# A change to a kernel

A Trainium2 kernel in raw Bass. Each change is traced through the code before it is run; then its result is given, and at the end why.

## The inputs

The reference program's inputs, by name, type and shape:

~~~text
x: float32 [6250, 96]
src: int32 [100000]
dst: int32 [100000]
edge_attr_4: float32 [100000, 4]
L0_gnn_W: float32 [96, 96]
L0_gnn_b: float32 [96]
L1_gnn_W_node: float32 [96, 96]
L1_gnn_b_node: float32 [96]
L1_gnn_g_node: float32 [96]
L1_gnn_beta_node: float32 [96]
L1_gnn_W_edge: float32 [4, 96]
L1_gnn_b_edge: float32 [96]
L1_gnn_g_edge: float32 [96]
L1_gnn_beta_edge: float32 [96]
L1_gnn_W_msg: float32 [288, 96]
L1_gnn_b_msg: float32 [96]
L1_gnn_g_msg: float32 [96]
L1_gnn_beta_msg: float32 [96]
L2_gnn_Wl1: float32 [96, 96]
L2_gnn_bl1: float32 [96]
L2_gnn_Wr1: float32 [96, 96]
L2_gnn_Wl2: float32 [96, 96]
L2_gnn_bl2: float32 [96]
L2_gnn_Wr2: float32 [96, 96]
L3_gnn_W1l: float32 [96, 96]
L3_gnn_b1: float32 [96]
L3_gnn_W1r: float32 [96, 96]
L3_gnn_W2l: float32 [96, 96]
L3_gnn_b2: float32 [96]
L3_gnn_W2r: float32 [96, 96]
~~~

## The kernel

This version passes the check below. Parts that the changes do not touch are left out, as marked.

~~~python
import math
from contextlib import ExitStack
import numpy as np
import concourse.bass as bass
from concourse import mybir
P = 128
F = 96
CH = 4
TE = CH * P
RING = 4
GT = 7
GC = GT * P
EDGE_DIM = 4
MSG_EPS = 1e-7
# ... lines 15 to 20 stand in the diff
SOFT, MESSAGE, MEAN = range(3)
PASSES = [SOFT, MESSAGE, MEAN, MEAN, MEAN, MEAN]
def edge_tiles(n_edges):
# ... lines 24 to 26 left out
def wait(eng, semaphore, value):
    if not (isinstance(value, int) and value <= 0):
        eng.wait_ge(semaphore, value)
class Chain:
    def __init__(self, eng, semaphore):
        self.eng, self.semaphore, self.base, self.n = eng, semaphore, 0, 0
    def do(self, instruction):
# ... lines 34 to 40 stand in the diff
    ALU = mybir.AluOpType
    ACT = mybir.ActivationFunctionType
    X = mybir.AxisListType.X
    n_nodes = x_in.shape[0]
    ET = edge_tiles(n_edges)
    EI = ET // RING
    EP = ET * TE
    NT = node_tiles(n_nodes)
    NG = NT // GT
    NP = NT * P
# ... lines 51 to 57 stand in the diff
            return ctx.enter_context(nc.sbuf_tensor(name, shape, t))
        def dram(name, shape, t=f32):
            return nc.dram_tensor(name, shape, t, kind="Internal").ap()
        def sem(name):
            return ctx.enter_context(nc.semaphore(name))
        def ring_sems(name):
            return [sem(f"{name}{s}") for s in range(RING)]
        def sems(suffix, names):
# ... lines 66 to 72 stand in the diff
        sign_dram = dram("sign_dram", [EP], i8)
        soft_sums = dram("soft_sums", [EP, 2 * F])
        sums = dram("sums", [EP, F])
# ... lines 76 to 79 left out
        def node_rows(table, g):
            return table.rearrange("(k p) f -> p k f", p=P)[:, bass.ds(g * GT, GT), :]
        gather_table = [relu_table, src_table, x_table, h_table, x_table, h_table]
        next_table = [None, x_table, h_table, x_table, h_table, None]
        ident = sb("ident", [P, P])
        ones = sb("ones", [P, P])
# ... lines 86 to 98 stand in the diff
        area = sb("area", [P, max(NT * 2 * F, 2 * RING * (TE + CH * F))])
        ends = area[:, 0:NT * 2 * F].rearrange("p (k f) -> p k f", f=2 * F)
        def parts_of(tensor):
            used = [0]
            def part(parts, width):
                used[0] += width
                assert used[0] <= tensor.shape[1], (used[0], tensor.shape)
                return tensor[0:parts, used[0] - width:used[0]]
            return part
        ring = parts_of(area)
        src_rows = ring(P, RING * CH * F).rearrange("p (s c f) -> p s c f", s=RING, c=CH)
        sum_ring = ring(F, RING * TE)
        num_ring = ring(F, RING * TE)
# ... lines 112 to 120 stand in the diff
        soft = parts_of(second)
        max_ring = soft(F, 1 + RING * TE)
        decay = soft(F, 2 * TE).rearrange("p (b e) -> p b e", b=2)
        weight = soft(F, 2 * TE).rearrange("p (b e) -> p b e", b=2)
        weighted = soft(F, 2 * TE).rearrange("p (b e) -> p b e", b=2)
# ... lines 126 to 142 stand in the diff
        mg_sum, mg_sq = sb("mg_sum", [F, ET]), sb("mg_sq", [F, ET])
        nd_sum, nd_sq = sb("nd_sum", [F, NG]), sb("nd_sq", [F, NG])
        mu, var, tmp = sb("mu", [F, 1]), sb("var", [F, 1]), sb("tmp", [F, 1])
# ... lines 146 to 150 left out
        s_row, t_row = sb("s_row", [P, F]), sb("t_row", [P, F])
        eps = sb("eps", [P, 1])
        mean, rstd = sb("mean", [P, GT]), sb("rstd", [P, GT])
        ps = ctx.enter_context(nc.psum_tensor("ps", [P, 8, 512], f32))
        def bank(b, parts=P, width=512):
            return ps[0:parts, b, 0:width]
        def node_major(b):
            return ps[:, b:b + 2, :].rearrange("p b (k n) -> p (b k) n", n=P)
        def feature_major(b):
            return ps[0:F, b:b + 2, :].rearrange("p b n -> p (b n)")[:, 0:GC]
        weights_landed, x_landed = sem("weights_landed"), sem("x_landed")
# ... lines 162 to 186 stand in the diff
                              " nh_kept nh_squared",
                        MEAN: " prepared turned xcopied"}.get(kind, "") + (" floored expd" if p == 4 else ""))
                for p, kind in enumerate(PASSES)]
        def over_tiles(eng, lead, lag=None):
            lead(0, 0)
            for s in range(RING):
                lead((s + 1) // RING, (s + 1) % RING)
                if lag:
                    lag(0, s)
            with eng.Fori(1, EI - 1) as u:
                for s in range(RING):
                    lead(u + (s + 1) // RING, (s + 1) % RING)
                    if lag:
                        lag(u, s)
            for s in range(RING):
                if s + 1 < RING:
                    lead(EI - 1, s + 1)
                if lag:
                    lag(EI - 1, s)
# ... lines 206 to 210 left out
        def over_groups(eng, lead, lag, chain=None, steps=0):
# ... lines 212 to 223 left out
            lag(NG - 1)
        def wait_for_tables(eng, p):
# ... lines 226 to 232 stand in the diff
            pass
        block = ctx.enter_context(nc.Block())
        @block.sync
        def _(sp):
            sp.dma_start(x_sb[:, 0:FULL, :], x_in[0:FULL * P, :].rearrange("(k p) f -> p k f", p=P)).then_inc(x_landed, 16)
            sp.wait_ge(consts_made, 1)
            sp.dma_start(x_sb[0:REST, FULL, :], x_in[FULL * P:n_nodes, :]).then_inc(x_landed, 16)
# ... lines 240 to 246 stand in the diff
                sp.dma_start(row[n][:, :], rows_in[k:k + 1, :]).then_inc(weights_landed, 16)
            for k, n in enumerate(COLUMNS):
# ... lines 249 to 273 stand in the diff
                def store(g):
# ... lines 275 to 282 stand in the diff
                    else:
                        sp.wait_ge(n["normed"], g + 1)
                        if isinstance(g, int) and g == NG - 1:
# ... lines 286 to 289 left out
                            sp.dma_start(out[FULL * P:n_nodes, :], ng[0:REST, FULL - done, :]).then_inc(out_stored, 16)
                        else:
                            sp.dma_start(node_rows_out(g), ng).then_inc(n["stored"], 16)
# ... lines 293 to 295 left out
            sp.wait_ge(node[-1]["stored"], 16 * (NG - (FULL == (NG - 1) * GT)))
            sp.wait_ge(out_stored, 16)
        @block.gpsimd
        def _(pool):
            chain = Chain(pool, pool_step)
# ... lines 301 to 319 stand in the diff
                    use, t = p * EI + u, u * RING + s
                    wait(pool, idx_landed[s], (use + 1) * 16)
                    wait(pool, e["turned"], t - RING + 1)
                    pool.sem_inc(gathers_begun, 1)
                    for c in range(CH):
# ... lines 325 to 338 stand in the diff
                    for k in range(g * GT, (g + 1) * GT):
                        wide = 2 * F if kind == SOFT else F
# ... lines 341 to 385 stand in the diff
                    wait(pe, src_gathered[s], (p * EI + u + 1) * 16 * CH)
                    wait(pe, e["weighed"] if kind == SOFT else e["summed"], t - 1)
                    for c in range(CH):
                        last = nc.tensor.transpose(ps[0:F, s % 2, c * P:(c + 1) * P], src_rows[:, s, c, :], ident[:, :])
                    last.then_inc(e["turned"], 1)
                def score(u, s):
                    t = u * RING + s
                    wait(pe, e["hrelu"], t + 1)
# ... lines 394 to 404 stand in the diff
                    wait(pe, e["summed"], t + 1)
                    wait(pe, e["copied"], t - 1)
                    for r, b in ((sum_ring, 2), (num_ring, 4))[0:2 if kind == SOFT else 1]:
                        for c in range(CH):
                            last = nc.tensor.transpose(ps[:, b + s % 2, c * F:(c + 1) * F],
                                                       r[:, (s * CH + c) * P:(s * CH + c + 1) * P], ident[0:F, 0:F])
                    last.then_inc(e["back"], 1)
# ... lines 412 to 458 left out
                def project_nodes(g):
# ... lines 460 to 467 left out
                    for k in range(GT):
                        last = nc.tensor.matmul(node_major(6)[:, k, 0:F], fx[:, k * P:(k + 1) * P], W["W_src"][:, :],
                                                start=True, stop=True)
                    last.then_inc(n["src_made"], 1)
                    for c, w in ((0, 512), (512, GC - 512)):
                        last = nc.tensor.matmul(feature_major(4)[:, c:c + w], W["W_node"][:, :], fx[:, c:c + w],
# ... lines 474 to 476 left out
                    for k in range(GT):
                        last = nc.tensor.matmul(node_major(6)[:, k, 0:F], fx[:, k * P:(k + 1) * P], W["W_dst"][:, :],
                                                start=True, stop=True)
                    last.then_inc(n["dst_made"], 1)
                def turn_features(g):
                    pe.wait_ge(n["copied"], g + 1)
                    wait(pe, n["normed"], g)
                    for k in range(GT):
                        last = nc.tensor.transpose(node_major(4)[:, k, 0:F], fx[:, k * P:(k + 1) * P], ident[0:F, 0:F])
                    last.then_inc(n["mixed"], 1)
# ... lines 487 to 490 left out
                else:
                    over_groups(pe, turn_nodes, mix)
# ... lines 493 to 499 stand in the diff
            for p, kind in enumerate(PASSES):
                e, n = edge[p], node[p]
# ... lines 502 to 504 left out
                def relu_and_stats(o, i, bias, total, squares, t, v, done, squared):
                    wait(act, squared, t)
                    if v < TE:
                        last = nc.scalar.activation(o[:, v:TE], i[:, v:TE], ACT.Relu, bias=bias)
                    if v:
                        last = nc.scalar.activation(o[:, 0:v], i[:, 0:v], ACT.Relu, bias=bias, accum_out=total[:, bass.ds(t, 1)])
# ... lines 511 to 621 left out
        def _(dve):
# ... lines 623 to 629 left out
            v.tensor_scalar(h_sb, x_sb[:, :, :], 0.0, MSG_EPS, ALU.max, ALU.add).then_inc(relu_made, 1)
            dve.wait_ge(seq_landed, 32)
            v.tensor_tensor(flag8[:, 0, :], seq_now, seq_before, ALU.is_equal).then_inc(flag_made, 1)
            dve.wait_ge(flag_made, 1)
# ... lines 634 to 661 stand in the diff
            dve.wait_ge(prefix_summed, 1)
            chain.do(v.tensor_copy(total[:, :], bank(2, P, NT)))
# ... lines 664 to 668 left out
            chain.do(v.tensor_copy(end_i[:, :], end_f[:, :]))
            chain.do(v.tensor_scalar(end_j[:, :], end_i[:, :], P - 1, CH // 2, ALU.bitwise_and, ALU.logical_shift_left))
# ... lines 671 to 677 stand in the diff
                chain.do(v.reduce_sum(var[:, :], squares, axis=X))
                chain.do(v.tensor_scalar(mu[:, :], mu[:, :], 1.0 / count, None, ALU.mult))
                chain.do(v.tensor_tensor(tmp[:, :], mu[:, :], mu[:, :], ALU.mult))
                chain.do(v.scalar_tensor_tensor(var[:, :], var[:, :], 1.0 / count, tmp[:, :], ALU.mult, ALU.subtract))
                v.tensor_scalar(var[:, :], var[:, :], 0.0, None, ALU.max).then_inc(coef_var_made, 1)
                dve.wait_ge(coef_rooted, number)
# ... lines 684 to 687 left out
            for p, kind in enumerate(PASSES):
                e, n = edge[p], node[p]
                wait_for_tables(dve, p)
                def start_from_zero():
                    at = RING * TE - 1
# ... lines 693 to 696 left out
                def last_of(r, s):
                    at = s * TE - 1 if s else RING * TE - 1
# ... lines 699 to 704 stand in the diff
                    wait(dve, flags_landed[s], (p * EI + u + 1) * 16)
                    wait(dve, e["back"], t - RING + 1)
                    wait(dve, e["summed"], t)
                    v.tensor_tensor_scan(out=slot(sum_ring, s), data0=flags[:, s, :],
                                         data1=msg_ring[:, s, :] if kind == MESSAGE else bank(s % 2, F),
                                         initial=last_of(sum_ring, s), op0=ALU.mult, op1=ALU.add).then_inc(e["summed"], 1)
                def running_max(u, s):
                    t, b = u * RING + s, s % 2
                    wait(dve, e["turned"], t + 1)
                    wait(dve, flags_landed[s], (p * EI + u + 1) * 16)
                    if s == 0 and not (isinstance(u, int) and u == 0):
                        v.tensor_copy(max_ring[:, 0:1], max_ring[:, RING * TE:RING * TE + 1]).then_inc(e["wrapped"], 1)
                        dve.wait_ge(e["wrapped"], u)
                    now = max_ring[:, 1 + s * TE:1 + (s + 1) * TE]
# ... lines 719 to 728 stand in the diff
                    t, b = u * RING + s, s % 2
                    dve.wait_ge(e["expd"], t + 1)
                    v.tensor_tensor(weighted[:, b, :], weight[:, b, :], bank(b, F), ALU.mult).then_inc(e["weighed"], 1)
                    wait(dve, e["back"], t - RING + 1)
                    wait(dve, e["summed"], t)
                    v.tensor_tensor_scan(out=slot(sum_ring, s), data0=decay[:, b, :], data1=weight[:, b, :],
                                         initial=last_of(sum_ring, s), op0=ALU.mult, op1=ALU.add)
                    dve.wait_ge(e["weighed"], t + 1)
                    v.tensor_tensor_scan(out=slot(num_ring, s), data0=decay[:, b, :], data1=weighted[:, b, :],
                                         initial=last_of(num_ring, s), op0=ALU.mult, op1=ALU.add).then_inc(e["summed"], 1)
                if kind == MESSAGE:
                    dve.wait_ge(edge[0]["squared"], ET)
                    norm_coefs(1, ef_sum[:, :], ef_sq[:, :], n_edges, col["g_edge"], col["beta_edge"], s_ef, t_ef)
                    v.tensor_scalar(w_ef_scaled[:, :], W["W_ef"][:, :], s_ef[:, :], None, ALU.mult).then_inc(ef_coefs_made, 1)
                    dve.wait_ge(node[0]["nh_squared"], NG)
                    norm_coefs(2, nd_sum[:, :], nd_sq[:, :], n_nodes, col["g_node"], col["beta_node"], s_nd, t_nd)
                    dve.wait_ge(ef_bias_summed, 1)
                    v.tensor_tensor(msg_bias[:, :], bank(2, F, 1), col["b_msg"][:, :], ALU.add).then_inc(msg_bias_made, 1)
# ... lines 747 to 752 stand in the diff
                    dve.wait_ge(e["squared"], ET)
                    norm_coefs(3, mg_sum[:, :], mg_sq[:, :], n_edges, col["g_msg"], col["beta_msg"], s_mg, t_mg)
                    v.tensor_scalar(diag_s[:, :], ident[0:F, 0:F], s_mg[:, :], None, ALU.mult)
                    v.tensor_scalar(diag_t[:, :], ident[0:F, 0:F], t_mg[:, :], None, ALU.mult).then_inc(diags_made, 1)
# ... lines 757 to 778 left out
                def soft_prepare(g):
# ... lines 780 to 786 left out
                    v.tensor_tensor(grp, num_g, of_group(x_sb, g), ALU.add).then_inc(n["prepared"], 1)
                def prepare(g):
                    dve.wait_ge(ends_ready, p * NG + g + 1)
                    wait(dve, n["turned"], g)
                    v.tensor_tensor(grp, ends[:, bass.ds(g * GT, GT), 0:F], every(rdeg, g), ALU.mult)\
                     .then_inc(n["prepared"], 1)
                def add_and_norm(g):
                    dve.wait_ge(n["mixed"], g + 1)
                    wait(dve, n["normed"], g)
                    chain.do(v.tensor_tensor(res, mixed, of_group(x_sb, g), ALU.add))
                    layer_norm(g)
# ... lines 798 to 804 stand in the diff
                    result_free(g)
                    v.tensor_scalar(ng, mixed, 0.0, None, ALU.max).then_inc(n["normed"], 1)
                def elu(g):
# ... lines 808 to 811 left out
                    dve.wait_ge(n["expd"], g + 1)
                    result_free(g)
                    v.scalar_tensor_tensor(ng, sq, -1.0, res, ALU.add, ALU.add).then_inc(n["normed"], 1)
# ... lines 815 to 835 left out
def kernel(**inputs):
# ... lines 837 to 839 left out
    n_edges, ep = a["src"].shape[0], edge_tiles(a["src"].shape[0]) * TE
    def padded(v, fill):
        return np.concatenate([v, np.full((ep - n_edges,), fill, v.dtype)])
    def by_tile(v):
        return np.ascontiguousarray(v.reshape(-1, CH, P).transpose(0, 2, 1))
    w_msg = a["L1_gnn_W_msg"]
    matrices = [a["L0_gnn_W"], a["L1_gnn_W_node"], w_msg[0:F], w_msg[F:2 * F], w_msg[2 * F:3 * F]]
    matrices += [a[n].T for n in ("L2_gnn_Wl1", "L2_gnn_Wr1", "L2_gnn_Wl2", "L2_gnn_Wr2",
# ... lines 848 to 862 stand in the diff
    }
    nc = bacc.Bacc("TRN2", target_bir_lowering=False, num_devices=1)
# ... lines 865 to 868 left out
~~~

## The check

Each version is built for the chip and then run in the instruction-level simulator with its race detector on. The run must end, and the outputs must be finite and agree with the reference within bounds. A version can fail by a data race, a semaphore race, a deadlock, NaN or inf, wrong values, a read of memory that it has not written, or a refusal by the build. The simulator fills memory that was never written with NaN and refuses most reads of bytes that still belong to an earlier tile.

## Change 1, to the kernel above

~~~diff
--- before.py
+++ after.py
@@ -15,6 +15,8 @@
 EPS = 1e-5
 BIG = 1e38
 HC = 8
+PARTS = 3
+AK = PARTS * PARTS * EDGE_DIM
 MATRICES = ["W0", "W_node", "W_src", "W_dst", "W_ef", "W2l1", "W2r1", "W2l2", "W2r2", "W3l1", "W3r1", "W3l2", "W3r2"]
 ROWS = ["b0", "b21", "b22", "b31", "b32"]
 COLUMNS = ["b_node", "g_node", "beta_node", "b_edge", "g_edge", "beta_edge", "b_msg", "g_msg", "beta_msg"]
@@ -34,7 +36,7 @@
         self.n += 1
         instruction.then_inc(self.semaphore, 1)
         self.eng.wait_ge(self.semaphore, self.base + self.n)
-def build(nc, n_edges, x_in, src_in, dst_in, dst_cols_in, dst_seq_in, attr_in, w_edge_in, matrices_in, rows_in,
+def build(nc, n_edges, x_in, src_in, dst_cols_in, dst_before_in, dst_seq_in, attr_in, w_edge_in, matrices_in, rows_in,
           columns_in, out):
     dt = mybir.dt
     f32, i32, i8, bf16 = dt.float32, dt.int32, dt.int8, dt.bfloat16
@@ -51,7 +53,9 @@
     FULL = n_nodes // P
     REST = n_nodes - FULL * P
     SEQ = EP // P
-    HI = SEQ // HC // 2
+    CN = EP // P
+    CB = math.ceil(CN / P)
+    HI = CN // HC // 2
     ctx = ExitStack()
     with ctx:
         def sb(name, shape, t=f32):
@@ -66,7 +70,9 @@
             return {n: sem(f"{n}_{suffix}") for n in names.split()}
         relu_table = dram("relu_table", [NP, F])
         src_table = dram("src_table", [NP, F])
-        dst_table = dram("dst_table", [NP, F])
+        dst_table = dram("dst_table", [NP + P, F])
+        rank_dram = dram("rank_dram", [EP], i8)
+        attr_parts = dram("attr_parts", [AK, EP], bf16)
         x_table = dram("x_table", [NP, F])
         h_table = dram("h_table", [NP, F])
         flag_dram = dram("flag_dram", [EP], i8)
@@ -86,13 +92,16 @@
         W = {n: sb(f"m_{n}", [F, F]) for n in MATRICES}
         row = {n: sb(f"r_{n}", [1, F]) for n in ROWS}
         col = {n: sb(f"c_{n}", [F, 1]) for n in COLUMNS}
-        w_edge = sb("w_edge", [EDGE_DIM, F])
+        w_edge = sb("w_edge", [AK, F])
+        w_edge_parts = sb("w_edge_parts", [AK, F], bf16)
         w_ef_scaled = sb("w_ef_scaled", [F, F])
         x_sb = sb("x_sb", [P, NT, F])
         hidden = sb("hidden", [P, NP])
         h_sb = hidden[:, 0:NT * F].rearrange("p (k f) -> p k f", f=F)
         node_feat = hidden[0:F, :]
         end_row = sb("end_row", [P, NT], i32)
+        dst_row = sb("dst_row", [P, NT], i32)
+        first_rank = sb("first_rank", [1, CN], i32)
         deg, has, rdeg = sb("deg", [P, NT]), sb("has", [P, NT]), sb("rdeg", [P, NT])
         def of_group(t, g):
             return t[:, bass.ds(g * GT, GT)]
@@ -112,9 +121,9 @@
         dst_rows = ring(P, RING * CH * F).rearrange("p (s c f) -> p s c f", s=RING, c=CH)
         out_ring = sb("out_ring", [P, RING, CH, 2 * F])
         idx_src = [sb(f"idx_src{s}", [P, CH], i32) for s in range(RING)]
-        idx_dst = [sb(f"idx_dst{s}", [P, CH], i32) for s in range(RING)]
+        ranks = sb("ranks", [P, RING, TE], i8)
         flags = sb("flags", [F, RING, TE], i8)
-        attr = sb("attr", [EDGE_DIM, RING, TE])
+        attr = sb("attr", [AK, RING, TE], bf16)
         dump = sb("dump", [F, GC])
         relu_dump = sb("relu_dump", [F, TE])
         second = sb("second", [P, 7680])
@@ -126,17 +135,30 @@
         message = parts_of(second)
         h_ring = message(F, 2 * TE).rearrange("p (b e) -> p b e", b=2)
         msg_ring = message(F, RING * TE).rearrange("p (b e) -> p b e", b=RING)
+        rank_hot = message(P, 2 * TE).rearrange("p (b e) -> p b e", b=2)
         nodes = parts_of(second)
         grp, xg, res, sq, ng, dg = [nodes(P, GT * F).rearrange("p (k f) -> p k f", f=F) for _ in range(6)]
         fa, fx = nodes(F, GC), nodes(F, GC)
         first = parts_of(area)
         seq_now, seq_before, seq_int = [first(P, SEQ).bitcast(i32) for _ in range(3)]
-        cols_lo, cols_hi = first(P, SEQ), first(P, SEQ)
-        iota_lo, iota_hi = first(P, P), first(P, NT)
-        tri = first(P, P)
+        before_int, started = first(P, CN).bitcast(i32), first(1, CN)
+        running = sb("running", [1, CN])
+        tri = sb("tri", [P, P])
+        attr_bf = [first(P, EP * EDGE_DIM // P // 2).bitcast(bf16) for _ in range(PARTS)]
+        split = parts_of(second)
+        attr_f, attr_rest = split(P, EP * EDGE_DIM // P), split(P, EP * EDGE_DIM // P)
+        w_rest = sb("w_rest", [AK, F])
+        w_part = [sb(f"w_part{i}", [AK, F], bf16) for i in range(PARTS)]
+        cols_lo, cols_hi = sb("cols_lo", [P, CN], bf16), sb("cols_hi", [P, CN], bf16)
+        starts = sb("starts", [P, CN], bf16)
+        tri_bf, ones_bf = sb("tri_bf", [P, P], bf16), sb("ones_bf", [P, 1], bf16)
+        iota_lo, iota_hi = sb("iota_lo", [P, P, HC], bf16), sb("iota_hi", [P, NT, HC], bf16)
+        iota_p, node_number = sb("iota_p", [P, 1]), sb("node_number", [P, NT])
+        rank8 = sb("rank8", [P, CB, P], i8)
+        others, all_with = sb("others", [P, NT]), sb("all_with", [P, 1])
         flag8 = sb("flag8", [P, 2, SEQ], i8)
-        hot_lo = sb("hot_lo", [P, 2, HC, P], bf16)
-        hot_hi = sb("hot_hi", [P, 2, HC, NT], bf16)
+        hot_lo = sb("hot_lo", [P, 2, P, HC], bf16)
+        hot_hi = sb("hot_hi", [P, 2, NT, HC], bf16)
         end_f, end_i, end_j = sb("end_f", [P, NT]), sb("end_i", [P, NT], i32), sb("end_j", [P, NT], i32)
         total, before = sb("total", [P, NT]), sb("before", [P, NT])
         ef_sum, ef_sq = sb("ef_sum", [F, ET]), sb("ef_sq", [F, ET])
@@ -162,25 +184,31 @@
         cols_landed, seq_landed = sem("cols_landed"), sem("seq_landed")
         pool_step, consts_made = sem("pool_step"), sem("consts_made")
         dve_step = sem("dve_step")
-        flag_made, flag_stored = sem("flag_made"), sem("flag_stored")
+        flag_made = sem("flag_made")
+        attr_in_landed, parts_split = sem("attr_in_landed"), sem("parts_split")
+        setup_stored = sem("setup_stored")
+        SETUP_STORES = 2 + 2 + 2 * PARTS * PARTS + CB
+        ranks_summed, ranks_made = sem("ranks_summed"), sem("ranks_made")
+        starts_made = sem("starts_made")
         hot_made, hot_used, deg_counted, deg_made, prefix_summed = (
             sem("hot_made"), sem("hot_used"), sem("deg_counted"), sem("deg_made"), sem("prefix_summed"))
-        index_made, relu_made, relu_stored = sem("index_made"), sem("relu_made"), sem("relu_stored")
+        index_made, relu_made = sem("index_made"), sem("relu_made")
         ef_coefs_made, ef_bias_summed, msg_bias_made = sem("ef_coefs_made"), sem("ef_bias_summed"), sem("msg_bias_made")
         diags_made, rows_spread = sem("diags_made"), sem("rows_spread")
-        idx_landed, idx_dst_landed, flags_landed = ring_sems("idx_landed"), ring_sems("idx_dst_landed"), ring_sems("flags_landed")
+        idx_landed, flags_landed = ring_sems("idx_landed"), ring_sems("flags_landed")
         attr_landed = ring_sems("attr_landed")
-        src_gathered, dst_gathered = ring_sems("src_gathered"), ring_sems("dst_gathered")
+        src_gathered = ring_sems("src_gathered")
+        window_landed, ranks_landed = ring_sems("window_landed"), ring_sems("ranks_landed")
         sums_stored = ring_sems("sums_stored")
-        ends_landed = [sem(f"ends_landed{g}") for g in range(NG)]
+        ends_landed = [sem(f"ends_landed{b}") for b in range(2)]
         ends_ready = sem("ends_ready")
         var_summed, rooted = sem("var_summed"), sem("rooted")
         coef_var_made, coef_rooted = sem("coef_var_made"), sem("coef_rooted")
         gathers_begun = sem("gathers_begun")
         out_stored = sem("out_stored")
         EDGE = "turned summed back copied"
-        edge = [sems(f"e{p}", EDGE + {SOFT: " hid hrelu squared maxed masked scored expd weighed wrapped",
-                                      MESSAGE: " hid hrelu squared relued"}.get(kind, ""))
+        edge = [sems(f"e{p}", EDGE + {SOFT: " hid hrelu squared maxed scored expd weighed wrapped",
+                                      MESSAGE: " hid hrelu squared relued placed"}.get(kind, ""))
                 for p, kind in enumerate(PASSES)]
         node = [sems(f"n{p}", "copied mixed normed stored" + (" kept" if p < len(PASSES) - 1 else "")
                      + {SOFT: " prepared turned turned2 copied2 src_made src_kept dst_made dst_kept dst_stored nh_made"
@@ -226,7 +254,7 @@
             if p:
                 eng.wait_ge(node[p - 1]["stored"], 16 * NG)
             if PASSES[p] == MESSAGE:
-                eng.wait_ge(node[p - 1]["dst_stored"], 16 * NG)
+                eng.wait_ge(node[p - 1]["dst_stored"], 16 * NT)
         def norms_before(p):
             return NG * {0: 0, 1: 1, 3: 2, 5: 3}[p]
         def nothing(*where):
@@ -240,7 +268,9 @@
             sp.dma_start(seq_now, dst_seq_in[1:1 + EP].rearrange("(p j) -> p j", p=P)).then_inc(seq_landed, 16)
             sp.dma_start(seq_before, dst_seq_in[0:EP].rearrange("(p j) -> p j", p=P)).then_inc(seq_landed, 16)
             sp.dma_start(seq_int, dst_cols_in).then_inc(cols_landed, 16)
-            sp.dma_start(w_edge[:, :], w_edge_in).then_inc(weights_landed, 16)
+            sp.dma_start(before_int, dst_before_in).then_inc(cols_landed, 16)
+            sp.dma_start(w_edge[:, :], w_edge_in).then_inc(attr_in_landed, 16)
+            sp.dma_start(attr_f, attr_in.rearrange("(p j) -> p j", p=P)).then_inc(attr_in_landed, 16)
             for k, n in enumerate(MATRICES):
                 sp.dma_start(W[n][:, :], matrices_in[k, :, :]).then_inc(weights_landed, 16)
             for k, n in enumerate(ROWS):
@@ -249,25 +279,45 @@
                 sp.dma_start(col[n][:, :], columns_in[k, :, :]).then_inc(weights_landed, 16)
             sp.wait_ge(relu_made, 1)
             sp.dma_start(relu_table.rearrange("(k p) f -> p k f", p=P), hidden[:, 0:NT * F].rearrange(
-                "p (k f) -> p k f", f=F)).then_inc(relu_stored, 16)
+                "p (k f) -> p k f", f=F)).then_inc(setup_stored, 16)
+            sp.wait_ge(consts_made, 2)
+            sp.dma_start(dst_table[NP:NP + P, :], s_row[:, :]).then_inc(setup_stored, 16)
             sp.wait_ge(flag_made, 2)
             for d, b in ((flag_dram, 0), (sign_dram, 1)):
-                sp.dma_start(d.rearrange("(p j) -> p j", p=P), flag8[:, b, :]).then_inc(flag_stored, 16)
-            sp.wait_ge(flag_stored, 32)
+                sp.dma_start(d.rearrange("(p j) -> p j", p=P), flag8[:, b, :]).then_inc(setup_stored, 16)
+            sp.wait_ge(ranks_made, 1)
+            for b in range(CB):
+                m = min(P, CN - b * P)
+                sp.dma_start(rank_dram[b * P * P:(b * P + m) * P].rearrange("(c e) -> c e", e=P), rank8[0:m, b, :])\
+                  .then_inc(setup_stored, 16)
+            sp.wait_ge(parts_split, 2)
+            for i in range(PARTS):
+                for j in range(PARTS):
+                    at = (i * PARTS + j) * EDGE_DIM
+                    sp.dma_start(attr_parts[at:at + EDGE_DIM, :].rearrange("a e -> (a e)").rearrange("(p j) -> p j", p=P),
+                                 attr_bf[i]).then_inc(setup_stored, 16)
+                    sp.dma_start(w_edge_parts[at:at + EDGE_DIM, :], w_part[j][at:at + EDGE_DIM, :]).then_inc(setup_stored, 16)
+            sp.wait_ge(setup_stored, 16 * SETUP_STORES)
+            ranks_t = rank_dram.rearrange("(t e) -> t e", e=TE)
             for p, kind in enumerate(PASSES):
                 e, n = edge[p], node[p]
+                if kind == MESSAGE:
+                    wait_for_tables(sp, p)
                 def load(u, s):
                     use, t = p * EI + u, u * RING + s
                     one = bass.ds(t, 1)
                     wait(sp, src_gathered[s], use * 16 * CH)
                     sp.dma_start(idx_src[s][:, :], src_in[one, :, :].rearrange("a p c -> (a p) c")).then_inc(idx_landed[s], 16)
                     if kind == MESSAGE:
-                        wait(sp, dst_gathered[s], u * 16 * CH)
-                        sp.dma_start(idx_dst[s][:, :], dst_in[one, :, :].rearrange("a p c -> (a p) c"))\
-                          .then_inc(idx_dst_landed[s], 16)
+                        wait(sp, e["placed"], t - RING + 1)
+                        sp.dma_start(ranks[:, s, :], ranks_t[one, :].to_broadcast([P, TE])).then_inc(ranks_landed[s], 16)
+                        wait(sp, e["turned"], t - RING + 1)
+                        for c in range(CH):
+                            at = sp.value_load(first_rank[0:1, bass.ds(t * CH + c, 1)], min_val=0, max_val=NP)
+                            sp.dma_start(dst_rows[:, s, c, :], dst_table[bass.ds(at, P), :]).then_inc(window_landed[s], 16)
                     if kind != MEAN:
                         wait(sp, e["hid"], t - RING + 1)
-                        sp.dma_start(attr[:, s, :], attr_in[:, bass.ds(t * TE, TE)]).then_inc(attr_landed[s], 16)
+                        sp.dma_start(attr[:, s, :], attr_parts[:, bass.ds(t * TE, TE)]).then_inc(attr_landed[s], 16)
                     wait(sp, e["summed"], t - RING + 1)
                     sp.dma_start(flags[:, s, :], flag_t[p][one, :].to_broadcast([F, TE])).then_inc(flags_landed[s], 16)
                 over_tiles(sp, load)
@@ -275,8 +325,6 @@
                     if kind == SOFT:
                         sp.wait_ge(n["src_kept"], g + 1)
                         sp.dma_start(node_rows(src_table, g), xg).then_inc(n["stored"], 16)
-                        sp.wait_ge(n["dst_kept"], g + 1)
-                        sp.dma_start(node_rows(dst_table, g), dg).then_inc(n["dst_stored"], 16)
                     elif p < len(PASSES) - 1:
                         sp.wait_ge(n["normed"], g + 1)
                         sp.dma_start(node_rows(next_table[p], g), ng).then_inc(n["stored"], 16)
@@ -301,19 +349,35 @@
             nc.gpsimd.memset(x_sb[:, FULL:NT, :], 0.0).then_inc(consts_made, 1)
             nc.gpsimd.memset(ones[:, :], 1.0)
             nc.gpsimd.memset(eps[:, :], EPS)
-            nc.gpsimd.memset(tri, 1.0)
+            nc.gpsimd.memset(tri[:, :], 1.0)
             chain.do(nc.gpsimd.memset(ident[:, :], 0.0))
             nc.gpsimd.affine_select(out=ident[:, :], in_=ident[:, :], compare_op=ALU.not_equal, fill=1.0, base=0,
                                     pattern=[[-1, P]], channel_multiplier=1)
-            nc.gpsimd.affine_select(out=tri, in_=tri, compare_op=ALU.is_ge, fill=0.0, base=0,
+            nc.gpsimd.affine_select(out=tri[:, :], in_=tri[:, :], compare_op=ALU.is_ge, fill=0.0, base=0,
                                     pattern=[[1, P]], channel_multiplier=-1)
-            nc.gpsimd.iota(iota_lo, pattern=[[1, P]], base=0, channel_multiplier=0, allow_small_or_imprecise_dtypes=True)
-            nc.gpsimd.iota(iota_hi, pattern=[[1, NT]], base=0, channel_multiplier=0, allow_small_or_imprecise_dtypes=True)\
-              .then_inc(consts_made, 1)
+            def iota(t, pattern, step):
+                return nc.gpsimd.iota(t, pattern=pattern, base=0, channel_multiplier=step,
+                                      allow_small_or_imprecise_dtypes=True)
+            iota(iota_lo[:, :, :], [[1, P], [0, HC]], 0)
+            iota(iota_p[:, :], [[0, 1]], 1)
+            iota(node_number[:, :], [[P, NT]], 1)
+            nc.gpsimd.memset(ones_bf[:, :], 1.0)
+            nc.gpsimd.memset(s_row[:, :], 0.0)
+            nc.gpsimd.memset(tri_bf[:, :], 1.0)
+            chain.do(iota(iota_hi[:, :, :], [[1, NT], [0, HC]], 0))
+            chain.do(nc.gpsimd.affine_select(out=tri_bf[:, :], in_=tri_bf[:, :], compare_op=ALU.is_ge, fill=0.0, base=0,
+                                             pattern=[[1, P]], channel_multiplier=-1))
+            nc.gpsimd.memset(tri_bf[0:1, :], 0.0).then_inc(consts_made, 1)
+            pool.wait_ge(attr_in_landed, 32)
+            chain.do(nc.gpsimd.tensor_copy(attr_bf[0], attr_f))
+            chain.do(nc.gpsimd.tensor_tensor(attr_rest, attr_f, attr_bf[0], ALU.subtract))
+            chain.do(nc.gpsimd.tensor_copy(attr_bf[1], attr_rest))
+            chain.do(nc.gpsimd.tensor_tensor(attr_rest, attr_rest, attr_bf[1], ALU.subtract))
+            nc.gpsimd.tensor_copy(attr_bf[2], attr_rest).then_inc(parts_split, 1)
             for p, kind in enumerate(PASSES):
                 e, n = edge[p], node[p]
                 if p == 0:
-                    pool.wait_ge(relu_stored, 16)
+                    pool.wait_ge(setup_stored, 16 * SETUP_STORES)
                     pool.wait_ge(index_made, 1)
                 wait_for_tables(pool, p)
                 def gather(u, s):
@@ -325,14 +389,11 @@
                         pool.indirect_dma_start(out=src_rows[:, s, c, :], out_offset=None, in_=gather_table[p],
                                                 in_offset=bass.IndirectOffsetOnAxis(ap=idx_src[s][:, c:c + 1], axis=0))\
                             .then_inc(src_gathered[s], 16)
-                    if kind == MESSAGE:
-                        wait(pool, idx_dst_landed[s], (u + 1) * 16)
-                        pool.sem_inc(gathers_begun, 1)
-                        for c in range(CH):
-                            pool.indirect_dma_start(out=dst_rows[:, s, c, :], out_offset=None, in_=dst_table,
-                                                    in_offset=bass.IndirectOffsetOnAxis(ap=idx_dst[s][:, c:c + 1], axis=0))\
-                                .then_inc(dst_gathered[s], 16)
                 over_tiles(pool, gather)
+                def ends_of(g):
+                    groups = p * len(range(g % 2, NG, 2)) + g // 2 + 1
+                    pool.wait_ge(ends_landed[g % 2], 16 * GT * groups)
+                    pool.sem_inc(ends_ready, 1)
                 for s in range(RING):
                     pool.wait_ge(sums_stored[s], 16 * EI * (p + 1))
                 for g in range(NG):
@@ -341,45 +402,58 @@
                         pool.indirect_dma_start(out=ends[:, k, 0:wide], out_offset=None,
                                                 in_=soft_sums if kind == SOFT else sums,
                                                 in_offset=bass.IndirectOffsetOnAxis(ap=end_row[:, k:k + 1], axis=0))\
-                            .then_inc(ends_landed[g], 16)
+                            .then_inc(ends_landed[g % 2], 16)
                     if g:
-                        pool.wait_ge(ends_landed[g - 1], 16 * GT * (p + 1))
-                        pool.sem_inc(ends_ready, 1)
-                pool.wait_ge(ends_landed[NG - 1], 16 * GT * (p + 1))
-                pool.sem_inc(ends_ready, 1)
+                        ends_of(g - 1)
+                ends_of(NG - 1)
+                if kind == SOFT:
+                    for g in range(NG):
+                        pool.wait_ge(n["dst_kept"], g + 1)
+                        for k in range(GT):
+                            at = dst_row[:, g * GT + k:g * GT + k + 1]
+                            pool.indirect_dma_start(out=dst_table, out_offset=bass.IndirectOffsetOnAxis(ap=at, axis=0),
+                                                    in_=dg[:, k, :], in_offset=None).then_inc(n["dst_stored"], 16)
         @block.tensor
         def _(pe):
             pe.wait_ge(consts_made, 2)
-            pe.wait_ge(weights_landed, 16 * (len(MATRICES) + len(ROWS) + len(COLUMNS) + 1))
-            pe.wait_ge(hot_made, 1)
-            nc.tensor.matmul(bank(0, P, NT), hot_lo[:, 0, 0, :], hot_hi[:, 0, 0, :], start=True, stop=False)
-            for c in range(1, HC):
-                last = nc.tensor.matmul(bank(0, P, NT), hot_lo[:, 0, c, :], hot_hi[:, 0, c, :], start=False, stop=False)
-            last.then_inc(hot_used, 1)
-            def count(number, b):
+            pe.wait_ge(weights_landed, 16 * (len(MATRICES) + len(ROWS) + len(COLUMNS)))
+            pe.wait_ge(starts_made, 1)
+            for b in range(CB):
+                m = min(P, CN - b * P)
+                nc.tensor.matmul(ps[0:m, 4 + b // 4, (b % 4) * P:(b % 4 + 1) * P], starts[:, b * P:b * P + m], tri_bf[:, :],
+                                 start=True, stop=True)
+            for h in range(2):
+                last = nc.tensor.matmul(bank(2 + h, 1, CN // 2), ones_bf[:, :], starts[:, h * CN // 2:(h + 1) * CN // 2],
+                                        start=True, stop=True)
+            last.then_inc(ranks_summed, 1)
+            def count(number, b, start=False, stop=False):
                 pe.wait_ge(hot_made, number + 1)
                 for c in range(HC):
-                    last = nc.tensor.matmul(bank(0, P, NT), hot_lo[:, b, c, :], hot_hi[:, b, c, :], start=False, stop=False)
-                last.then_inc(hot_used, 1)
-            count(1, 1)
+                    last = nc.tensor.matmul(bank(0, P, NT), hot_lo[:, b, :, c], hot_hi[:, b, :, c],
+                                            start=start and c == 0, stop=stop and c == HC - 1)
+                return last
+            count(0, 0, start=True).then_inc(hot_used, 1)
+            count(1, 1).then_inc(hot_used, 1)
             with pe.Fori(1, HI - 1) as i:
-                count(2 * i, 0)
-                count(2 * i + 1, 1)
-            count(2 * HI - 2, 0)
-            pe.wait_ge(hot_made, 2 * HI)
-            for c in range(HC):
-                last = nc.tensor.matmul(bank(0, P, NT), hot_lo[:, 1, c, :], hot_hi[:, 1, c, :], start=False, stop=c == HC - 1)
+                count(2 * i, 0).then_inc(hot_used, 1)
+                count(2 * i + 1, 1).then_inc(hot_used, 1)
+            count(2 * HI - 2, 0).then_inc(hot_used, 1)
+            last = count(2 * HI - 1, 1, stop=True)
             last.then_inc(deg_counted, 1)
             pe.wait_ge(deg_made, 1)
-            nc.tensor.matmul(bank(1, P, NT), tri, deg[:, :], start=True, stop=True)
-            nc.tensor.matmul(bank(2, P, NT), ones[:, :], deg[:, :], start=True, stop=True).then_inc(prefix_summed, 1)
+            pe.wait_ge(ranks_made, 1)
+            nc.tensor.matmul(bank(1, P, NT), tri[:, :], deg[:, :], start=True, stop=True)
+            nc.tensor.matmul(bank(2, P, NT), ones[:, :], deg[:, :], start=True, stop=True)
+            nc.tensor.matmul(bank(3, P, NT), tri[:, :], has[:, :], start=True, stop=True)
+            nc.tensor.matmul(bank(4, P, NT), ones[:, :], has[:, :], start=True, stop=True).then_inc(prefix_summed, 1)
+            pe.wait_ge(setup_stored, 16 * SETUP_STORES)
             for p, kind in enumerate(PASSES):
                 e, n = edge[p], node[p]
                 def project(u, s):
                     t = u * RING + s
                     wait(pe, attr_landed[s], (p * EI + u + 1) * 16)
                     wait(pe, e["hrelu"], t - 1)
-                    nc.tensor.matmul(bank(6 + s % 2, F), w_edge[:, :], attr[:, s, :], start=True, stop=True)\
+                    nc.tensor.matmul(bank(6 + s % 2, F), w_edge_parts[:, :], attr[:, s, :], start=True, stop=True)\
                       .then_inc(e["hid"], 1)
                 def turn(u, s):
                     t = u * RING + s
@@ -394,11 +468,13 @@
                     wait(pe, e["relued"], t - 1)
                     nc.tensor.matmul(bank(s % 2, F), w_ef_scaled[:, :], h_ring[:, s % 2, :], start=True, stop=False)
                     wait(pe, src_gathered[s], (p * EI + u + 1) * 16 * CH)
-                    wait(pe, dst_gathered[s], (u + 1) * 16 * CH)
+                    wait(pe, window_landed[s], (u + 1) * 16 * CH)
+                    wait(pe, e["placed"], t + 1)
                     for c in range(CH):
-                        for rows in (src_rows, dst_rows):
-                            last = nc.tensor.matmul(ps[0:F, s % 2, c * P:(c + 1) * P], rows[:, s, c, :], ident[:, :],
-                                                    start=False, stop=c == CH - 1 and rows is dst_rows)
+                        at = slice(c * P, (c + 1) * P)
+                        nc.tensor.matmul(ps[0:F, s % 2, at], src_rows[:, s, c, :], ident[:, :], start=False, stop=False)
+                        last = nc.tensor.matmul(ps[0:F, s % 2, at], dst_rows[:, s, c, :], rank_hot[:, s % 2, at],
+                                                start=False, stop=c == CH - 1)
                     last.then_inc(e["turned"], 1)
                 def turn_back(u, s):
                     t = u * RING + s
@@ -493,7 +569,7 @@
         @block.scalar
         def _(act):
             act.wait_ge(consts_made, 2)
-            act.wait_ge(weights_landed, 16 * (len(MATRICES) + len(ROWS) + len(COLUMNS) + 1))
+            act.wait_ge(weights_landed, 16 * (len(MATRICES) + len(ROWS) + len(COLUMNS)))
             def coef_root(number):
                 act.wait_ge(coef_var_made, number)
                 nc.scalar.activation(var[:, :], var[:, :], ACT.Sqrt, bias=eps[0:F, :]).then_inc(coef_rooted, 1)
@@ -634,28 +710,47 @@
             v.tensor_scalar(flag8[:, 1, :], flag8[:, 0, :], 2.0, -1.0, ALU.mult, ALU.add).then_inc(flag_made, 1)
             for t in (ef_sum, ef_sq, mg_sum, mg_sq):
                 v.memset(t[:, :], 0.0)
-            dve.wait_ge(cols_landed, 16)
-            chain.do(v.tensor_scalar(seq_now, seq_int, P - 1, None, ALU.bitwise_and))
-            chain.do(v.tensor_copy(cols_lo, seq_now))
-            chain.do(v.tensor_scalar(seq_now, seq_int, 7, None, ALU.arith_shift_right))
-            chain.do(v.tensor_copy(cols_hi, seq_now))
+            dve.wait_ge(cols_landed, 32)
+            v.tensor_tensor(starts[:, :], seq_int, before_int, ALU.not_equal).then_inc(starts_made, 1)
+            chain.do(v.tensor_scalar(seq_before, seq_int, 7, None, ALU.arith_shift_right))
+            chain.do(v.tensor_copy(cols_hi[:, :], seq_before))
+            chain.do(v.tensor_scalar(seq_before, seq_int, P - 1, None, ALU.bitwise_and))
+            chain.do(v.tensor_copy(cols_lo[:, :], seq_before))
             dve.wait_ge(consts_made, 2)
             def hot(i, b, number):
                 wait(dve, hot_used, number - 1)
                 at = bass.ds(i * 2 * HC + b * HC, HC)
-                v.tensor_tensor(hot_lo[:, b, :, :], cols_lo[:, at].unsqueeze(2).to_broadcast([P, HC, P]),
-                                iota_lo.unsqueeze(1).to_broadcast([P, HC, P]), ALU.is_equal)
-                v.tensor_tensor(hot_hi[:, b, :, :], cols_hi[:, at].unsqueeze(2).to_broadcast([P, HC, NT]),
-                                iota_hi.unsqueeze(1).to_broadcast([P, HC, NT]), ALU.is_equal).then_inc(hot_made, 1)
+                v.tensor_tensor(hot_hi[:, b, :, :], cols_hi[:, at].unsqueeze(1).to_broadcast([P, NT, HC]),
+                                iota_hi[:, :, :], ALU.is_equal)
+                v.tensor_tensor(hot_lo[:, b, :, :], cols_lo[:, at].unsqueeze(1).to_broadcast([P, P, HC]),
+                                iota_lo[:, :, :], ALU.is_equal).then_inc(hot_made, 1)
             for b in range(2):
                 hot(0, b, b)
             with dve.Fori(1, HI) as i:
                 for b in range(2):
                     hot(i, b, 2 * i + b)
+            dve.wait_ge(attr_in_landed, 32)
+            chain.do(v.tensor_copy(w_part[0][:, :], w_edge[:, :]))
+            chain.do(v.tensor_tensor(w_rest[:, :], w_edge[:, :], w_part[0][:, :], ALU.subtract))
+            chain.do(v.tensor_copy(w_part[1][:, :], w_rest[:, :]))
+            chain.do(v.tensor_tensor(w_rest[:, :], w_rest[:, :], w_part[1][:, :], ALU.subtract))
+            v.tensor_copy(w_part[2][:, :], w_rest[:, :]).then_inc(parts_split, 1)
+            dve.wait_ge(ranks_summed, 1)
+            for b in range(CB):
+                m = min(P, CN - b * P)
+                v.tensor_copy(rank8[0:m, b, :], ps[0:m, 4 + b // 4, (b % 4) * P:(b % 4 + 1) * P])
+            for h in range(2):
+                chain.do(v.tensor_copy(started[:, h * CN // 2:(h + 1) * CN // 2], bank(2 + h, 1, CN // 2)))
+            now = running[:, :]
+            chain.do(v.tensor_tensor_scan(out=now, data0=started, data1=started, initial=0.0, op0=ALU.add, op1=ALU.bypass))
+            chain.do(v.tensor_tensor(now, now, started, ALU.subtract))
+            chain.do(v.tensor_tensor(now, now, starts[0:1, :], ALU.add))
+            chain.do(v.tensor_scalar(now, now, -1.0, None, ALU.add))
+            v.tensor_copy(first_rank[:, :], now).then_inc(ranks_made, 1)
             dve.wait_ge(deg_counted, 1)
-            v.tensor_copy(deg[:, :], bank(0, P, NT)).then_inc(deg_made, 1)
+            chain.do(v.tensor_copy(deg[:, :], bank(0, P, NT)))
+            v.tensor_scalar(has[:, :], deg[:, :], 1.0, None, ALU.min).then_inc(deg_made, 1)
             dve.wait_ge(deg_made, 1)
-            chain.do(v.tensor_scalar(has[:, :], deg[:, :], 1.0, None, ALU.min))
             chain.do(v.tensor_scalar(rdeg[:, :], deg[:, :], 1.0, None, ALU.max))
             chain.do(v.reciprocal(rdeg[:, :], rdeg[:, :]))
             chain.do(v.tensor_tensor(rdeg[:, :], rdeg[:, :], has[:, :], ALU.mult))
@@ -671,7 +766,20 @@
             chain.do(v.tensor_scalar(end_row[:, :], end_i[:, :], 7, CH - 1, ALU.logical_shift_right, ALU.bitwise_and))
             chain.do(v.tensor_tensor(end_j[:, :], end_j[:, :], end_row[:, :], ALU.bitwise_or))
             chain.do(v.tensor_scalar(end_i[:, :], end_i[:, :], 9, 9, ALU.logical_shift_right, ALU.logical_shift_left))
-            v.tensor_tensor(end_row[:, :], end_i[:, :], end_j[:, :], ALU.bitwise_or).then_inc(index_made, 1)
+            chain.do(v.tensor_tensor(end_row[:, :], end_i[:, :], end_j[:, :], ALU.bitwise_or))
+            chain.do(v.tensor_copy(total[:, :], bank(4, P, NT)))
+            chain.do(v.tensor_tensor_scan(out=before[:, :], data0=total[:, :], data1=total[:, :], initial=0.0,
+                                          op0=ALU.add, op1=ALU.bypass))
+            chain.do(v.tensor_copy(all_with[:, :], before[:, NT - 1:NT]))
+            chain.do(v.tensor_tensor(before[:, :], before[:, :], total[:, :], ALU.subtract))
+            chain.do(v.tensor_tensor(end_f[:, :], before[:, :], bank(3, P, NT), ALU.add))
+            chain.do(v.tensor_tensor(end_f[:, :], end_f[:, :], has[:, :], ALU.subtract))
+            chain.do(v.tensor_tensor(others[:, :], node_number[:, :], end_f[:, :], ALU.subtract))
+            chain.do(v.tensor_scalar(others[:, :], others[:, :], all_with[:, :], None, ALU.add))
+            chain.do(v.tensor_tensor(end_f[:, :], end_f[:, :], others[:, :], ALU.subtract))
+            chain.do(v.tensor_tensor(end_f[:, :], end_f[:, :], has[:, :], ALU.mult))
+            chain.do(v.tensor_tensor(end_f[:, :], end_f[:, :], others[:, :], ALU.add))
+            v.tensor_copy(dst_row[:, :], end_f[:, :]).then_inc(index_made, 1)
             dve.wait_ge(index_made, 1)
             def norm_coefs(number, total, squares, count, g, beta, s, t):
                 chain.do(v.reduce_sum(mu[:, :], total, axis=X))
@@ -699,6 +807,12 @@
                     return r[:, at:at + 1]
                 def slot(r, s):
                     return r[:, s * TE:(s + 1) * TE]
+                def place(u, s):
+                    t = u * RING + s
+                    wait(dve, ranks_landed[s], (u + 1) * 16)
+                    wait(dve, e["turned"], t - 1)
+                    v.tensor_scalar(rank_hot[:, s % 2, :], ranks[:, s, :], iota_p[:, :], None, ALU.is_equal)\
+                     .then_inc(e["placed"], 1)
                 def scan(u, s):
                     t = u * RING + s
                     wait(dve, e["relued"] if kind == MESSAGE else e["turned"], t + 1)
@@ -719,10 +833,10 @@
                     v.tensor_tensor_scan(out=now, data0=flags[:, s, :], data1=bank(b, F),
                                          initial=max_ring[:, s * TE:s * TE + 1], op0=ALU.mult, op1=ALU.max)\
                      .then_inc(e["maxed"], 1)
-                    dve.wait_ge(e["maxed"], t + 1)
+                    dve.wait_ge(e["maxed"], 2 * t + 1)
                     v.scalar_tensor_tensor(decay[:, b, :], flags[:, s, :], BIG, max_ring[:, s * TE:(s + 1) * TE],
-                                           ALU.mult, ALU.min).then_inc(e["masked"], 1)
-                    dve.wait_ge(e["masked"], t + 1)
+                                           ALU.mult, ALU.min).then_inc(e["maxed"], 1)
+                    dve.wait_ge(e["maxed"], 2 * t + 2)
                     v.tensor_tensor(decay[:, b, :], decay[:, b, :], now, ALU.subtract)
                     v.tensor_tensor(weight[:, b, :], bank(b, F), now, ALU.subtract).then_inc(e["scored"], 1)
                 def soft_scan(u, s):
@@ -747,6 +861,8 @@
                 start_from_zero()
                 if kind == SOFT:
                     over_tiles(dve, running_max, soft_scan)
+                elif kind == MESSAGE:
+                    over_tiles(dve, place, scan)
                 else:
                     over_tiles(dve, nothing, scan)
                 if kind == MESSAGE:
@@ -798,7 +914,7 @@
                 def norm_and_keep(g):
                     add_and_norm(g)
                     dve.wait_ge(n["dst_made"], g + 1)
-                    wait(dve, n["dst_stored"], g * 16)
+                    wait(dve, n["dst_stored"], g * 16 * GT)
                     v.tensor_copy(dg, node_major(6)[:, 0:GT, 0:F]).then_inc(n["dst_kept"], 1)
                 def relu(g):
                     dve.wait_ge(n["mixed"], g + 1)
@@ -848,15 +964,16 @@
                                   "L3_gnn_W1l", "L3_gnn_W1r", "L3_gnn_W2l", "L3_gnn_W2r")]
     rows = [a[n] for n in ("L0_gnn_b", "L2_gnn_bl1", "L2_gnn_bl2", "L3_gnn_b1", "L3_gnn_b2")]
     columns = [a["L1_gnn_" + n] for n in COLUMNS]
+    dst_sequence = np.concatenate([np.full((1,), -1, a["dst"].dtype), padded(a["dst"], -1)])
     arrays = {
         "x_dram": a["x"],
         "src_dram": by_tile(padded(a["src"], 0)),
-        "dst_dram": by_tile(padded(a["dst"], 0)),
-        "dst_columns_dram": np.ascontiguousarray(padded(a["dst"], -1).reshape(-1, P).T),
-        "dst_sequence_dram": np.concatenate([np.full((1,), -1, a["dst"].dtype), padded(a["dst"], -1)]),
+        "dst_columns_dram": np.ascontiguousarray(dst_sequence[1:].reshape(-1, P).T),
+        "dst_before_dram": np.ascontiguousarray(dst_sequence[:-1].reshape(-1, P).T),
+        "dst_sequence_dram": dst_sequence,
         "attr_dram": np.ascontiguousarray(np.concatenate(
-            [a["edge_attr_4"], np.zeros((ep - n_edges, EDGE_DIM), a["edge_attr_4"].dtype)]).T),
-        "w_edge_dram": a["L1_gnn_W_edge"],
+            [a["edge_attr_4"], np.zeros((ep - n_edges, EDGE_DIM), a["edge_attr_4"].dtype)]).T).reshape(-1),
+        "w_edge_dram": np.tile(a["L1_gnn_W_edge"], (PARTS * PARTS, 1)),
         "matrices_dram": np.stack(matrices),
         "rows_dram": np.stack(rows),
         "columns_dram": np.stack(columns)[:, :, None],
~~~

### Trace

1. Hunks in order.
 - Constants: PARTS=3, AK=36.
 - Tables: dst_table gets P more rows; rank_dram and attr_parts are new.
 - SBUF: w_edge_parts, ranks, dst_row and first_rank are new, and attr becomes bf16 [36, 4, 512]. rank_hot is cut from `second`. before_int, started and attr_bf are cut from `area`, and attr_f and attr_rest from `second`. The columns, iotas and hot tiles become bf16.
 - Semaphores: setup_stored, parts_split, ranks_made, starts_made, window_landed, ranks_landed and placed are new; ends_landed has two entries; masked merges into maxed.
 - SP: setup stores, then window loads at a register row.
 - Pool: constants, attribute split, scatter of dg into dst_table.
 - PE: rank sums, counting, prefix of has, matmul with rank_hot.
 - DVE: starts, ranks, dst_row, place, maxed.
 - Host: arrays reshaped.

2. Are the ranks right? starts[e, c] is 1 where dst differs from its predecessor. The rank8 matmul sums starts over partitions 1..e, because row 0 of tri_bf is zero. first_rank is the exclusive sum over earlier columns plus starts[0,c] minus 1. Column 0 gives 0+1-1=0. Local rank is at most 127 and fits int8. first_rank + local rank is the global rank.

3. Does dst_row match? `tri` gives an inclusive prefix of has; adding before and subtracting has gives the exclusive rank. Nodes without edges get node_number - rank + all_with. The result is a permutation of 0..NP-1, so the scatter has unique rows. Padding edges take rank all_with; at the latest this is row NP, which the s_row store has zeroed. A window at NP ends at NP+P, the table's size.

4. SETUP_STORES = 2+2+18+CB. Stores are relu and pad rows (2), flag and sign (2), 9 pairs (18), and CB rank stores. The sum agrees, and SP, Pool and PE all wait for it.

5. ends_landed by parity: with p=0, g=0 waits 16*7*1, and g=2 waits 16*7*2. Group g+1 is issued only after ends_of(g-1), so no later DMA of the same parity can fill a wait. Pass p adds p times the groups of that parity. Closed.

6. maxed: t=0 waits 1 then 2; t=5 waits 11 then 12. Each wait follows its own increment on DVE, and the printed lines show no other waiter.

7. Counting: hot_used is incremented for 2*HI-1 batches; DVE's last wait is 2*HI-2. The last count increments deg_counted. Bank 0 starts with c=0 and start=True only, so its group is intact. Rank sums use banks 2 to 5. The later prefix matmuls reuse 2, 3 and 4 after ranks_made, which follows DVE's reads. Closed.

8. Message ring: load t waits placed t-3 for ranks[s] and turned t-3 for dst_rows[s]. score waits window_landed 64*(u+1) and placed t+1. place(t) waits turned t-1, so slot s%2 was released by tile t-2. For t=0 nothing is needed. SP's register load of first_rank comes after ranks_made. No cycle: place runs one tile ahead of scan, and PE needs only the current place.

9. Does rank_hot clash with old tiles? It covers columns 3072..4095 of `second`; dg covers 3360..4031. DVE enters the message pass after dst_stored 16*NT, so the scatter has finished reading dg. norm_and_keep waits g*16*GT, the full sum of the scatters issued before. SP's waits before the window loads also cover ends in `area`.

10. Who releases attr_f? SP writes it at columns 0..4*CN-1 of `second`. Pool reads it in `tensor_copy(attr_bf[0], attr_f)` and in the following subtract, and signals the end by parts_split. SP is the only printed waiter of parts_split. max_ring starts at column 0 of `second`, and running_max takes `initial=max_ring[:, s * TE:s * TE + 1]`. For t=0 that column must hold an initial value before the first turned wait. start_from_zero is the place for it; its remaining lines are left out.

11. What does DVE know when it reaches start_from_zero in pass 0? Its waits are attr_in_landed, ranks_summed, deg_counted, prefix_summed and index_made. PE signals prefix_summed after deg_made and ranks_made only; `pe.wait_ge(setup_stored, 16 * SETUP_STORES)` comes after that. Pool's only contribution is consts_made 2, before the split. `if p:` skips the table waits for p=0. Nothing orders an initial write of max_ring after Pool's read of attr_f.

12. The same question for `area`: attr_bf starts after 3*SEQ+2*CN = 5*CN columns and takes 6*CN. SP's DMAs read it until setup_stored fills. sum_ring starts at 1536, so its seed (`at = RING * TE - 1`) is column 3583; num_ring's is 5631. For CN=640, attr_bf covers 3200..7039 and contains both. For any CN from 326 to 1125 one of the two lies inside. DVE reaches these seeds without setup_stored, while SP issues 18 DMAs after ranks_made. DMA completion is only known by the full semaphore count, as the Trainium skill's page "DMA: Bandwidth & Descriptors" states. The overlap is a write under a DMA read with no order.

13. Could another DVE wait close it? The first scan waits turned, which PE raises after setup_stored. That protects later ring writes, but not the seeds before over_tiles. The old `area` held no buffer that a DMA or Pool read this late, so the old code had no need of such a wait. The hidden lines of start_from_zero are unchanged and cannot name parts_split or setup_stored in its new role.

14. Remaining places: Pool's chain steps cover the constants before consts_made 2. All bf16 operands lie in SBUF, and no Pool operand is in PSUM. The space total is not formed here; the added tiles are at most a few KiB each.

15. Forecast: arithmetic and ring handshakes hold. The weak point is reuse of attr_f and attr_bf by DVE's pass 0 seeds, which no semaphore orders after Pool's reads and SP's DMA reads. The race detector is expected to report it first; the residual doubt is the left-out seed lines.

Verdict before the run: it fails with a data race (chance of passing: 23 in 100).

### Result

The version failed with a data race.

~~~text
RaceCondition: Single-core race (core 0)
WRITE(area) without proper synchronization with prior op READ(area) that updates setup_stored to 352, but this WRITE only waited on setup_stored >= 0. The prior op is SDMA packets on HWDGE queue of SP (qSPDynamicHW) engines 0,1,2,3,4,5,6,7,8,9,10,11,12,13,14,15 (#56 on engine 0).
Prior Instruction I-114 :  SP DMACopy out=[dt.bfloat16@attr_parts_set+2007040:[[3136, 128], [1, 3136]]] in=[dt.bfloat16@area_set+10976:[[18816, 128], [1, 3136]]] queue=qSPDynamicHW mode=Copy oob_is_err=True cce_op=AluOpType.bypass single_packet=False ant_dge_precooked=True  update:S[setup_stored]+=16
Current Instruction I-7555 : DVE Memset wait:S[dve_step]>=41 out=[dt.float32@area_set+5631:[[9408, 96], [1, 1]]] mode=Const constant=0  update:S[dve_step]++1
~~~

## Trying a fix

Step 12 found it: CN is 784, so `attr_bf[1]` covers columns 5488 to 7055, and the Memset at 5631 is num_ring's seed. SP reads that part until `setup_stored` fills. DVE must wait for the full count, which also closes step 11's `attr_f` case.

~~~diff
--- before.py
+++ after.py
@@ -782,4 +782,5 @@
             v.tensor_copy(dst_row[:, :], end_f[:, :]).then_inc(index_made, 1)
             dve.wait_ge(index_made, 1)
+            dve.wait_ge(setup_stored, 16 * SETUP_STORES)
             def norm_coefs(number, total, squares, count, g, beta, s, t):
                 chain.do(v.reduce_sum(mu[:, :], total, axis=X))
~~~

SETUP_STORES is 22 + CB = 29, so DVE waits for 464, after every setup store has landed and Pool's split has ended. The stores need only signals that DVE has raised earlier, so no cycle arises, and no space or semaphore is added. The doubt lies in what the early stop hid: the scatters into `dst_table`, the window loads and the message ring have not been reached yet. Chance of passing: 70 in 100.

The patched version passed the check.

The run confirms that the wait removes the reported race and that the check ends; the patched version was not run on a chip. It cures the fault. The `attr_f` case in step 11 rests on left-out lines and was never reported. "The stores need only signals that DVE has raised earlier" is false: `consts_made` and one `parts_split` increment come from Pool. Pool raises both without waiting for DVE, so the conclusion that no cycle arises still holds. DVE's first seeds can no longer overlap the setup stores; by the printed lines a wait just before `start_from_zero()` in pass 0 would also do, but that was not run.

## Why change 1 failed

The deciding rule is from the Trainium skill's page "DMA: Bandwidth & Descriptors": only the full semaphore increment shows that a DMA has finished. Before the change the printed setup tiles in `area` had no late DMA reader; `tri`'s PE read was ordered by `prefix_summed`.

On a chip the memset could put zeros into one fp32 column, two bf16 attribute parts, on 96 partitions before the DMA copies them. Harm depends on timing; not run.

The trace in hindsight. Steps 11 and 12 decided it. With CN = 784 the `sum_ring` seed, 3583, lies in `started`; of the two seeds only `num_ring`'s is inside `attr_bf`. Step 12's "SP issues 18 DMAs after ranks_made" is false: 7 + 18 = 25 setup stores follow it, of which 9 read `attr_bf`. Step 11's "after deg_made and ranks_made only" is false: PE had also waited on `consts_made`, `weights_landed`, `starts_made` and `hot_made`, none of which orders the split stores. Step 11's list of DVE's waits is also incomplete: it leaves out, among others, `seq_landed`, `cols_landed` and `hot_used`, none of which orders them either. Step 1's statement that the hot tiles become bf16 is false: `hot_lo` and `hot_hi` were bf16 before and change only their layout, and of the iotas `iota_p` and `node_number` are fp32. Step 14's "All bf16 operands lie in SBUF" is false as written: `attr_parts`, which the DMAs write and read, is a bf16 table in DRAM; only the bf16 operands of the compute engines lie in SBUF. Steps 10 and 13 leaned on the left-out body of `start_from_zero`; the memset confirms the `area` seed. A `max_ring` seed over `attr_f` was not reported and is likely; the patched version orders it, because a full `setup_stored` follows `parts_split`.

To carry over. When setup data moves into a shared arena and is read late, check for every write that reuses its bytes, first seed writes included, that it is ordered after the last reader has finished. For a DMA reader, finished means the full count.
